# A change to a kernel

A Trainium2 kernel in raw Bass. Each change is traced through the code before it is run; then its result is given, and at the end why.

## The inputs

From the reference program:

~~~python
kernel_name = 'mk_flamingo_gated_d4_seqx_r4_ddd3a8'
~~~

The reference program's inputs, by name, type and shape:

~~~text
x: float32 [4, 512, 256]
ctx_512: float32 [4, 64, 128]
g_xattn: float32 [4]
g_ffn: float32 [4]
L0_xattn_Wk: float32 [256, 256]
L0_xattn_bk: float32 [256]
L0_xattn_Wq: float32 [256, 256]
L0_xattn_bq: float32 [256]
L0_xattn_Wv: float32 [256, 256]
L0_xattn_bv: float32 [256]
L0_xattn_Wck: float32 [128, 256]
L0_xattn_bck: float32 [256]
L0_xattn_Wcq: float32 [256, 256]
L0_xattn_bcq: float32 [256]
L0_xattn_Wcv: float32 [128, 256]
L0_xattn_bcv: float32 [256]
L0_xattn_Wp: float32 [256, 256]
L0_xattn_bp: float32 [256]
L0_ffn_W_fc: float32 [1024, 256]
L0_ffn_b_fc: float32 [1024]
L0_ffn_A_fc: float32 [16, 256]
L0_ffn_B_fc: float32 [1024, 16]
L0_ffn_W_proj: float32 [256, 1024]
L0_ffn_b_proj: float32 [256]
L0_ffn_A_proj: float32 [16, 1024]
L0_ffn_B_proj: float32 [256, 16]
L1_xattn_Wq: float32 [256, 256]
L1_xattn_Wkv: float32 [512, 128]
L1_xattn_Wo: float32 [256, 256]
L1_ffn_W_in: float32 [256, 1024]
L1_ffn_b_in: float32 [1024]
L1_ffn_W_out: float32 [1024, 256]
L1_ffn_b_out: float32 [256]
L2_xattn_Wq: float32 [256, 256]
L2_xattn_bq: float32 [256]
L2_xattn_Wk: float32 [128, 256]
L2_xattn_bk: float32 [256]
L2_xattn_Wv: float32 [128, 256]
L2_xattn_bv: float32 [256]
L2_ffn_w_g: float32 [256, 8]
L2_ffn_c_fc: float32 [8, 256, 1024]
L2_ffn_c_proj: float32 [8, 1024, 256]
L3_xattn_ln1_g: float32 [256]
L3_xattn_ln1_b: float32 [256]
L3_xattn_ln2_g: float32 [256]
L3_xattn_ln2_b: float32 [256]
L3_xattn_a1_wq: float32 [16, 256, 32]
L3_xattn_a1_wk: float32 [16, 256, 32]
L3_xattn_a1_wv: float32 [16, 256, 32]
L3_xattn_a1_li1_w: float32 [512, 256]
L3_xattn_a1_li1_b: float32 [256]
L3_xattn_a1_lnx_g: float32 [256]
L3_xattn_a1_lnx_b: float32 [256]
L3_xattn_a1_lny_g: float32 [256]
L3_xattn_a1_lny_b: float32 [256]
L3_xattn_a1_ln3_g: float32 [256]
L3_xattn_a1_ln3_b: float32 [256]
L3_xattn_a1_li2_w: float32 [256, 1024]
L3_xattn_a1_li2_b: float32 [1024]
L3_xattn_a1_li3_w: float32 [1024, 256]
L3_xattn_a1_li3_b: float32 [256]
L3_xattn_a2_wq: float32 [16, 256, 32]
L3_xattn_a2_wk: float32 [16, 128, 32]
L3_xattn_a2_wv: float32 [16, 128, 32]
L3_xattn_a2_li1_w: float32 [512, 256]
L3_xattn_a2_li1_b: float32 [256]
L3_xattn_a2_lnx_g: float32 [256]
L3_xattn_a2_lnx_b: float32 [256]
L3_xattn_a2_lny_g: float32 [128]
L3_xattn_a2_lny_b: float32 [128]
L3_xattn_a2_ln3_g: float32 [256]
L3_xattn_a2_ln3_b: float32 [256]
L3_xattn_a2_li2_w: float32 [256, 1024]
L3_xattn_a2_li2_b: float32 [1024]
L3_xattn_a2_li3_w: float32 [1024, 256]
L3_xattn_a2_li3_b: float32 [256]
L3_ffn_gate_w: float32 [16, 256]
L3_ffn_gate_bias: float32 [16]
L3_ffn_gate_proj: float32 [16, 352, 256]
L3_ffn_up_proj: float32 [16, 352, 256]
L3_ffn_down_proj: float32 [16, 256, 352]
L3_ffn_shared_gate_w: float32 [704, 256]
L3_ffn_shared_up_w: float32 [704, 256]
L3_ffn_shared_down_w: float32 [256, 704]
~~~

## The kernel

This version passes the check below. Parts that the changes do not touch are left out, as marked.

~~~python
import concourse.bass as bass
from concourse import mybir
from contextlib import ExitStack
F32 = mybir.dt.float32
U32 = mybir.dt.uint32
BF16 = mybir.dt.bfloat16
ALU = mybir.AluOpType
ACT = mybir.ActivationFunctionType
AX, AXY = mybir.AxisListType.X, mybir.AxisListType.XY
RMAX = bass.bass_isa.ReduceOp.max
P = 128
B, T, C = 4, 512, 256
# ... lines 13 to 19 left out
D0, D3 = 16, 32
SLOT = 32
G = H * SLOT // P
# ... lines 23 to 31 left out
PACKS = {
    "w0a": dict(wq=2 * 512, wk=2 * 512, wv=2 * 256, wcq=2 * 256, wck=256, wcv=256, wp=2 * 256,
                bq=4, bk=4, bcq=2, bck=2),
    "w0f": dict(wfc=2 * FF, wproj=FC * 256, bfc=FC),
    "w1a": dict(wq=2 * 256, wk=256, wv=256, wo=2 * 256),
    "w1f": dict(winT=FC * 256, wout=FC * 256, bin=FC),
    "w2a": dict(wq=2 * 256, wk=256, wv=256, bq=2, bk=2, wg=2 * E2),
    "w3a": dict(wq=2 * 512, wk=2 * 512, wv=2 * 512, li1=4 * 256, li2=2 * FF, li3=FC * 256,
                xg=2, xb=2, yg=2, yb=2, g3=2, b3=2, bh=FC),
    "w3b": dict(wq=2 * 512, wk=512, wv=512, li1=4 * 256, li2=2 * FF, li3=FC * 256,
                xg=2, xb=2, yg=1, yb=1, g3=2, b3=2, bh=FC),
    "w3g": dict(gw=2 * E3),
# ... lines 44 to 56 left out
def program(nc, x_in, ctxT_in, ctx_in, gates_in, packs_in, lora_in, rows_in, e2_in, e3_in,
            slots2, yslots2, slots3, yslots3, out):
    ctx = ExitStack()
    with ctx:
        def sems(stage, names):
            return dict(**{n: ctx.enter_context(nc.semaphore(f"{stage}_{n}")) for n in names.split()})
        LAY, at = {}, 0
        regions = [("X", NT * C), ("rows", NROWS),
# ... lines 65 to 67 left out
                   ("qT", 4 * T), ("kT", 4 * T), ("V", QT * 512), ("y", QT * 512), ("spare", 1024),
                   ("xn", QT * C), ("xT", KC * T), ("yT", KC * T), ("Pr", 2 * 1024), ("PT", 2 * 1024),
                   ("kv", 10368), ("wa", width("w0a") + width("w0f") + width("w1a")), ("wf", 2 * 2048 + FC)]
        for name, n in regions:
            LAY[name] = (at, n)
            at += n
        arena = ctx.enter_context(nc.sbuf_tensor("arena", [P, at], F32))
# ... lines 75 to 85 left out
        def region(name, off=0, n=None):
            a, size = LAY[name]
            n = size - off if n is None else n
            assert off + n <= at - a
            return arena[:, a + off:a + off + n]
        def view(name, pattern, start=0, cols=None, **k):
            return region(name, start, cols).rearrange(pattern, **k)
        PS = ctx.enter_context(nc.psum_tensor("PS", [P, 8, 512], F32))
# ... lines 94 to 105 left out
        qT = view("qT", "p (k n) -> p k n", n=T)
        kT = view("kT", "p (k n) -> p k n", n=T)
        hT = arena[:, LAY["qT"][0]:LAY["qT"][0] + FC * T].rearrange("p (k n) -> p k n", n=T)
# ... lines 109 to 112 left out
        turned2 = region("rows", L3ROWS, 4 * 256)
        xn_of = [xn, view("rows", "p (t c) -> p t c", L3ROWS + 4 * C, QT * C, c=C)]
        row = {n: region("rows", i * C, C) for i, n in enumerate(ROWS)}
        gbias = region("rows", len(ROWS) * C, E3)
        def pack_views(names, start, name):
            off = start
            res = {}
            for pk in names:
                d = {}
                for k, n in PACKS[pk].items():
                    d[k] = region(name, off, n)
                    off += n
                res[pk] = dict(**d)
            return res
        W = pack_views(["w0a", "w0f", "w1a"], 0, "wa")
        W.update(pack_views(["w1f"], 0, "wf"))
        W.update(pack_views(["w2a"], 0, "kv"))
        W3_OFF = width("w2a") + 64
        W.update(pack_views(["w3a", "w3b", "w3g"], W3_OFF, "kv"))
        KV3_OFF = W3_OFF + width("w3a") + width("w3b") + width("w3g")
        win = region("Pr", 0, 2 * FF)
        def kv_views(name, off, d):
            nch, heads = H * d // P, P // (2 * d)
            w = T + H * d
            both = region(name, off, B * w).rearrange("p (b w) -> p b w", b=B)
            kb = both[:, :, 0:T].rearrange("p b (c h n) -> p c b h n", c=nch, h=heads)
            vb = both[:, :, T:w].rearrange("p b (r e) -> p b r e", r=H // 2)
            off += B * w
            mine = region(name, off, w)
            keys, vals = mine[:, 0:T].rearrange("p (c n) -> p c n", c=nch), mine[:, T:w]
            return dict(k=kb, v=vb, d=d, nch=nch, heads=heads, both=both, mine=mine, keys=keys, vals=vals), off + w
# ... lines 144 to 150 stand in the diff
        assert o1 + KC * T + 768 <= 10368
        ctxdup = region("ctx", 0, B * 2 * TC).rearrange("p (b j n) -> p b j n", b=B, j=2)
        ctxT = region("ctx", B * 2 * TC, B * TC)
        so = [0]
        def scratch(n):
            so[0] += n
            assert so[0] <= LAY["small"][1], so[0]
            return small[:, so[0] - n:so[0]]
        stats = scratch(QT * 6)
        mv = scratch(QT * 2)
        rstd = scratch(QT)
        varp = scratch(QT)
        nmax = scratch(64)
        rsum = scratch(64)
        rrec = scratch(64)
        amax = scratch(16)
        mhalf = scratch(4)
        em = scratch(2)
# ... lines 169 to 174 stand in the diff
        cround = scratch(1)
        wcomb = scratch(NT * NX3)
        aw = scratch(3 * 16)
        ax = scratch(16)
        mv3 = mv.rearrange("p (t k) -> p t k", k=2)
        ld = sems("ld", "zeroed x ctx small w0a w0f w1a w1f w2a w3a w3b w3g stored ctx3 rows")
        cst = sems("const", "step ready masks shifted packed")
        norm = sems("norm", "var rstd biased")
        xf = sems("features", "xn_ready xT_psum xT_act xT_dve")
        N_L01, N_D, N_E, N_F, N_CTX, N_G, N_H = 0, 12, 16, 20, 24, 25, 49
        J_D, J_E, J_F, J_G, J_H = 12, 16, 20, 24, 40
        class Chain:
            def __init__(self, eng, sem, base=0, it=None, per=0):
                self.eng, self.sem, self.base, self.it, self.per, self.n = eng, sem, base, it, per, 0
            def value(self, n):
                return self.base + (n if self.it is None else self.it * self.per + n)
            def mark(self, ins):
                ins.then_inc(self.sem, 1)
                self.n += 1
                return self.n
            def wait(self, n):
                self.eng.wait_ge(self.sem, self.value(n))
            def link(self, ins):
                self.wait(self.mark(ins))
            def close(self):
                assert self.it is None or self.n == self.per, f"{self.sem}: {self.n} steps, {self.per} said"
            def after(self, iterations=1):
                return self.base + self.n * iterations
# ... lines 203 to 264 left out
        def dve_context(v, s, kv, bk, bv, tmp, ch):
            for c in range(kv["nch"]):
                v.wait_ge(s["kv_psum"], c + 1)
                src = PS[:, c, 0:B * TC].rearrange("p (b n) -> p b n", b=B)
                for x in range(kv["heads"]):
                    dst, mask = kv["k"][:, c, :, x, :], (group16, group32)[kv["d"] // 32][:, x:x + 1]
# ... lines 271 to 275 left out
            for b in range(B):
                v.wait_ge(s["kv_psum"], kv["nch"] + b + 1)
                src = PS[:, 4 + b, 0:H * kv["d"]]
                if bv is not None:
                    t = tmp[:, b * H * kv["d"]:(b + 1) * H * kv["d"]]
                    ch.link(nc.vector.tensor_tensor(t, src, bv, ALU.add))
                    src = t
                vb = kv["v"][:, b].rearrange("p r (j e) -> p r j e", j=2)
                for j in range(2):
                    nc.vector.tensor_scalar(
                        vb[:, :, j, :], src.rearrange("p (r j e) -> p r j e", j=2, e=kv["d"])[:, :, j, :],
                        half[:, j:j + 1], None, ALU.mult).then_inc(s["kv_ready"], 1)
        half = region("in64")
        def kv_count(kv):
            return kv["nch"] * kv["heads"] + B * 2
        STEPS = [(g, t) for g in range(G) for t in range(QT)]
        NS = len(STEPS) * 4
        SELF_SEMS = ("proj_psum proj_act proj_dve scores nmax probs pT_psum pT_act pT_dve rrec av raw")
        def widths(t, causal):
            return (list(range(t + 1)), (t + 1) * P) if causal else (list(range(t, QT)), T)
        def span(kt, causal):
            return (kt * P, T) if causal else (0, (kt + 1) * P)
        def turned(kt, causal):
            lo, hi = span(kt, causal)
            n = (hi - lo) // P
            home = turned2 if n == 2 and causal else BYLEN[n]
            return home.rearrange("p (h q) -> p h q", h=4)
        def per_chunk(cfg):
            return SLOT // cfg["d"]
        def chunk_of(cfg, g):
# ... lines 306 to 315 stand in the diff
            c, rest = divmod(h, P // cfg["d"])
            return (c * QT + t) * (P // cfg["d"]) + rest
        def sums_of(cfg, c):
            n = QT * 4 * per_chunk(cfg)
            return slice(c * n, (c + 1) * n)
        def ring_of(cfg):
            ring, at_step = [], []
            for g, t in STEPS:
                mine = []
                for i, kt in enumerate(widths(t, cfg["causal"])[0]):
                    masked = not cfg["causal"] and kt == t
                    mine.append((len(ring), "d" if masked or i % 2 == 0 else "a", kt))
                    ring.append(mine[-1][1])
                c, p = chunk_of(cfg, g)
                out = None
                if t == QT - 1 and p == per_chunk(cfg) - 1:
                    out = (len(ring), c)
                    ring.append("d")
                at_step.append((mine, out))
            return ring, at_step
        def upto(e, ring, r):
            return ring[:r + 1].count(e)
        def outs_of(cfg):
            return [out_[0] for _, out_ in ring_of(cfg)[1] if out_ is not None]
        def y_done(cfg, it, c):
            return tally(cfg, it, "pT_dve", upto("d", ring_of(cfg)[0], outs_of(cfg)[c]))
        def projections(cfg):
            return [("k", c) for c in range(cfg["nq"])] + [("v", t) for t in range(QT)] + [("q", c) for c in range(cfg["nq"])]
        def first_q(cfg):
            return cfg["nq"] + QT
        def by_engine(cfg, e):
            return [e in cfg["evac"][what] for what, _ in projections(cfg)]
        def counts(cfg):
            ring = ring_of(cfg)[0]
            return dict(proj_psum=len(projections(cfg)), proj_act=sum(by_engine(cfg, "a")),
# ... lines 351 to 362 left out
                    if on_a[i - 2]:
                        pe.wait_ge(s["proj_act"], tally(cfg, it, "proj_act", sum(on_a[:i - 1])))
                    if on_d[i - 2]:
                        pe.wait_ge(s["proj_dve"], tally(cfg, it, "proj_dve", sum(on_d[:i - 1])))
                for k in range(KC):
                    if what == "v":
                        ins = nc.tensor.matmul(PS[:, 6 + i % 2, 0:nv], cfg["xkv"][:, k, c * P:(c + 1) * P],
                                               cfg["wv"][:, k * nv:(k + 1) * nv], start=k == 0, stop=k == KC - 1)
                    else:
                        w = cfg["w" + what][:, k * nk + c * P:k * nk + (c + 1) * P]
                        src = cfg["xq"] if what == "q" else cfg["xkv"]
                        ins = nc.tensor.matmul(PS[:, 6 + i % 2, :], w, src[:, k, :], start=k == 0, stop=k == KC - 1)
                ins.then_inc(s["proj_psum"], 1)
        def pe_self(pe, s, it, cfg, ring_free=None):
            on_a, on_d = by_engine(cfg, "a"), by_engine(cfg, "d")
            pe.wait_ge(s["proj_act"], tally(cfg, it, "proj_act", sum(on_a)))
            pe.wait_ge(s["proj_dve"], tally(cfg, it, "proj_dve", sum(on_d)))
            ring, at_step = ring_of(cfg)
            def free_bank(r):
                if r >= 3:
                    if ring[r - 3] == "a":
                        pe.wait_ge(s["pT_act"], tally(cfg, it, "pT_act", upto("a", ring, r - 3)))
                    else:
                        pe.wait_ge(s["pT_dve"], tally(cfg, it, "pT_dve", upto("d", ring, r - 3)))
            for n in range(len(STEPS) + 1):
                if n < len(STEPS):
                    g, t = STEPS[n]
                    kts, w = widths(t, cfg["causal"])
# ... lines 391 to 399 stand in the diff
                    if cfg["causal"]:
                        for hh in range(4):
                            nc.tensor.matmul(PS[:, hh, t * P:w], ident16[:, :], causal16[:, :], start=False, stop=True
                                             ).then_inc(s["scores"], 1)
                if n >= 1:
                    m = n - 1
                    g, t = STEPS[m]
                    mine, out_ = at_step[m]
                    pe.wait_ge(s["probs"], tally(cfg, it, "probs", m * 4 + 4))
                    if m == 0 and ring_free is not None:
                        ring_free()
                    for r, e, kt in mine:
                        free_bank(r)
                        for hh in range(4):
                            ins = nc.tensor.transpose(PS[:, 4 + r % 3, hh * P:(hh + 1) * P],
                                                      PRB[(m * 4 + hh) % 6][:, kt * P:(kt + 1) * P], ident)
                        ins.then_inc(s["pT_psum"], 1)
                    if t == QT - 1:
                        last = mine[-1][0]
                        pe.wait_ge(s["pT_act"], tally(cfg, it, "pT_act", upto("a", ring, last)))
                        pe.wait_ge(s["pT_dve"], tally(cfg, it, "pT_dve", upto("d", ring, last)))
                        c, p = chunk_of(cfg, g)
                        if p == 0 and c >= 1:
                            pe.wait_ge(s["raw"], tally(cfg, it, "raw", c))
                        order = range(QT) if cfg["causal"] else range(QT - 1, -1, -1)
                        for i, kt in enumerate(order):
                            lo, hi = span(kt, cfg["causal"])
                            for hh in range(4):
                                h = head_of(cfg, g, hh)[2]
                                at_ = strip_of(cfg, h)
                                ins = nc.tensor.matmul(PS[at_:at_ + SLOT, 7, lo:hi], cfg["values"](kt, h),
                                                       turned(kt, cfg["causal"])[:, hh, :], start=p == 0 and i == 0,
# ... lines 432 to 441 left out
        def turn_copy(cfg, r, kt, t):
            lo, _ = span(kt, cfg["causal"])
            return (turned(kt, cfg["causal"])[:, :, t * P - lo:(t + 1) * P - lo],
                    PS[:, 4 + r % 3, :].rearrange("p (h q) -> p h q", h=4))
        def act_project(act, s, it, cfg):
            for i, (what, c) in enumerate(projections(cfg)):
                if "a" in cfg["evac"][what]:
                    act.wait_ge(s["proj_psum"], tally(cfg, it, "proj_psum", i + 1))
                    cfg["act_" + what](c, 6 + i % 2).then_inc(s["proj_act"], 1)
        def act_self(act, s, it, cfg):
            ring, at_step = ring_of(cfg)
            def exp(n, hh):
                g, t = STEPS[n]
                w = widths(t, cfg["causal"])[1]
                m = n * 4 + hh
# ... lines 457 to 459 left out
                col = sum_col(cfg, t, head_of(cfg, g, hh)[2])
                nc.scalar.activation(PRB[m % 6][:, 0:w], PS[:, hh, 0:w], ACT.Exp, bias=nmax[:, m:m + 1],
                                     accum_out=rsum[:, col:col + 1]).then_inc(s["probs"], 1)
            def turn(n, first, count):
                t = STEPS[n][1]
                mine = [x for x in at_step[n][0] if x[1] == "a"]
                for r, _, kt in mine[first:first + count]:
                    act.wait_ge(s["pT_psum"], tally(cfg, it, "pT_psum", r + 1))
                    to, of = turn_copy(cfg, r, kt, t)
                    nc.scalar.activation(to, of, ACT.Copy).then_inc(s["pT_act"], 1)
            for n in range(len(STEPS) + 1):
                for half in range(2):
                    if n < len(STEPS):
                        exp(n, 2 * half)
                        exp(n, 2 * half + 1)
                    if n >= 1:
                        turn(n - 1, half, 1)
                if n >= 1 and at_step[n - 1][1] is not None:
                    c = at_step[n - 1][1][1]
                    act.wait_ge(s["av"], tally(cfg, it, "av", c + 1))
                    nc.scalar.activation(qT[:, c, :], PS[:, 7, :], ACT.Copy).then_inc(s["raw"], 1)
        def dve_project(v, s, it, cfg):
            for i, (what, c) in enumerate(projections(cfg)):
                if "d" in cfg["evac"][what]:
                    v.wait_ge(s["proj_psum"], tally(cfg, it, "proj_psum", i + 1))
                    cfg["dve_" + what](c, 6 + i % 2).then_inc(s["proj_dve"], 1)
        def dve_self(v, s, it, cfg, ch, between=None):
            ring, at_step = ring_of(cfg)
            def top(n, hh):
                w = widths(STEPS[n][1], cfg["causal"])[1]
                m = n * 4 + hh
                v.wait_ge(s["scores"], tally(cfg, it, "scores", m + 1))
                nc.vector.tensor_reduce(nmax[:, m:m + 1], PS[:, hh, 0:w], AX, ALU.max, negate=True
                                        ).then_inc(s["nmax"], 1)
            def turn(n, first, count):
                t = STEPS[n][1]
                mine = [x for x in at_step[n][0] if x[1] == "d"]
                for r, _, kt in mine[first:first + count]:
# ... lines 498 to 505 left out
            for n in range(len(STEPS) + 1):
# ... lines 507 to 509 left out
                if n >= 1:
                    turn(n - 1, 0, 1)
# ... lines 512 to 514 left out
                if n >= 1:
                    turn(n - 1, 1, 3)
# ... lines 517 to 519 left out
                    if out_ is not None:
# ... lines 521 to 531 left out
                        nc.vector.tensor_tensor(qT[:, c, :], qT[:, c, :], PS[:, 4 + r % 3, :], ALU.mult
# ... lines 533 to 540 left out
        def pT_of(kv, r):
            c, rest = divmod(r, P // (2 * kv["d"]))
            half, slot = divmod(rest, kv["heads"] // 2)
            return region(("PT", "y")[half], (c * kv["heads"] // 2 + slot) * T, T)
        def keys_of(kv, b, rows, c):
            if b is None:
                return kv["keys"][rows, c, :]
            return kv["k"][rows, c, b].rearrange("p h n -> p (h n)")
# ... lines 549 to 558 left out
        def pe_cross_scores(pe, s, it, cfg, b, t):
# ... lines 560 to 565 left out
            for c in range(kv["nch"]):
                for half in range(2):
                    rows = slice(64 * half, 64 * half + 64)
                    ins = nc.tensor.matmul(PS[:, 2 * (t % 2) + half, c * per:(c + 1) * per],
                                           cfg["q"][rows, c, t * P:(t + 1) * P], keys_of(kv, b, rows, c),
# ... lines 571 to 584 left out
        def pe_cross_values(pe, s, it, cfg, b):
# ... lines 586 to 589 left out
            pairs, rows = P // (2 * d), 2 * d
            for c in range(nch):
                for i in range(pairs):
                    r = c * pairs + i
                    ins = nc.tensor.matmul(PS[rows * i:rows * (i + 1), av_bank(kv, c), :],
                                           values_of(kv, b, slice(r * rows, (r + 1) * rows)),
# ... lines 596 to 603 left out
        def act_cross_q(act, s, it, cfg):
            kv = cfg["kv"]
            n4 = 4 // kv["nch"]
            for c in range(kv["nch"]):
                if cfg["q_on"][c] == "a":
                    act.wait_ge(s["q_psum"], it * 4 + (c + 1) * n4)
                    nc.scalar.activation(cfg["q"][:, c, :], PS[:, 8 - kv["nch"] + c, :], ACT.Copy, scale=cfg["scale"]
                                         ).then_inc(s["q"], n4)
        def act_cross_probs(act, s, it):
# ... lines 613 to 617 left out
            for t in range(QT):
                if t + 1 < QT:
                    exp(t + 1)
                for i in range(2):
                    act.wait_ge(s["pT_psum"], (it * QT + t) * 2 + i + 1)
                    to = region(("PT", "y")[i], 0, 4 * T).rearrange("p (r n) -> p r n", r=4)[:, :, t * P:(t + 1) * P]
                    nc.scalar.activation(to, PS[:, 4 + i, :].rearrange("p (r n) -> p r n", r=4), ACT.Copy
                                         ).then_inc(s["pT"], 1)
        def act_cross_shares(act, s, it, cfg):
            n4 = 4 // cfg["kv"]["nch"]
            for c in range(cfg["kv"]["nch"]):
                act.wait_ge(s["share_psum"], it * 4 + (c + 1) * n4)
                nc.scalar.activation(share_of(c), PS[:, c, :], ACT.Copy).then_inc(s["share"], n4)
# ... lines 631 to 641 left out
        def dve_cross_q(v, s, it, cfg):
            kv = cfg["kv"]
            nch, n4 = kv["nch"], 4 // kv["nch"]
            for c in range(nch):
                if cfg["q_on"][c] == "d":
                    v.wait_ge(s["q_psum"], it * 4 + (c + 1) * n4)
                    of = PS[:, 8 - nch + c, :]
                    if cfg["bq"] is not None:
                        ins = nc.vector.tensor_scalar(cfg["q"][:, c, :], of, cfg["bq"][:, c:c + 1], cfg["scale"],
                                                      ALU.add, ALU.mult)
                    else:
                        ins = nc.vector.tensor_scalar(cfg["q"][:, c, :], of, cfg["scale"], None, ALU.mult)
# ... lines 654 to 666 left out
        def dve_cross_shares(v, s, it, cfg, ch, mine):
# ... lines 668 to 670 left out
            for half in range(2):
                ins = nc.vector.reciprocal(
                    rrec.rearrange("p (t c x h) -> p t c x h", t=QT, c=nch, x=2)[:, :, :, half, :],
                    rsum.rearrange("p (t x c h) -> p t x c h", t=QT, c=nch, x=2)[:, :, half, :, :])
# ... lines 675 to 680 left out
        def dve_cross_y(v, s, it, cfg, ch):
            kv = cfg["kv"]
            n4 = 4 // kv["nch"]
            for c in range(kv["nch"]):
                v.wait_ge(s["av"], it * 4 + (c + 1) * n4)
                v.wait_ge(s["share"], it * 4 + (c + 1) * n4)
                if cfg["adds"]:
                    ch.link(nc.vector.tensor_tensor(share_of(c), PS[:, av_bank(kv, c), :], share_of(c), ALU.mult))
                    ins = nc.vector.tensor_tensor(qT[:, c, :], qT[:, c, :], share_of(c), ALU.add)
                else:
                    ins = nc.vector.tensor_tensor(qT[:, c, :], PS[:, av_bank(kv, c), :], share_of(c), ALU.mult)
                ins.then_inc(s["y"], n4)
        OUT_SEMS = "out_psum res"
        def pe_out(s, cfg, bank0=0):
            nch = cfg["nch"]
            for t in range(QT):
                for c in range(nch):
                    ins = nc.tensor.matmul(PS[:, bank0 + t // 2, (t % 2) * C:(t % 2 + 1) * C], qT[:, c, t * P:(t + 1) * P],
# ... lines 699 to 711 left out
        def dve_residual(v, s, it, b, bank0, gate, bias, ch, src=None):
            if bias is not None:
                xr = X[:, bass.ds(b * QT, QT), :]
                ch.link(nc.vector.scalar_tensor_tensor(out=xr, in0=bias.unsqueeze(1).to_broadcast([P, QT, C]), scalar=gate,
# ... lines 716 to 746 left out
        def act_gelu(act, s, it, cfg):
            for f in range(FC):
                act.wait_ge(s["h_psum"], it * FC + f + 1)
                nc.scalar.activation(hT[:, f, :], PS[:, f % 4, :], ACT.Gelu, bias=cfg["b1"][:, f:f + 1]).then_inc(s["h"], 1)
# ... lines 751 to 757 left out
        lora = arena[0:RANK, LAY["Pr"][0]:LAY["Pr"][0] + 2 * (FF + C)]
# ... lines 759 to 775 left out
        def plain_copy_act():
            nc.scalar.activation(xT[:, 0, :], PS[:, 6, :], ACT.Copy).then_inc(xf["xT_act"], 1)
# ... lines 778 to 781 left out
        def scaled_copies(g, bb, g2=None, b2=None):
            def a():
                ins = nc.scalar.activation(xT[:, 0, :], PS[:, 6, :], ACT.Identity, bias=bb[:, 0:1], scale=g[:, 0:1])
                if g2 is not None:
                    ins = nc.scalar.activation(xT2[:, 0, :], PS[:, 6, :], ACT.Identity, bias=b2[:, 0:1],
                                               scale=g2[:, 0:1])
                ins.then_inc(xf["xT_act"], 1)
            def d():
                ins = nc.vector.tensor_scalar(xT[:, 1, :], PS[:, 7, :], g[:, 1:2], bb[:, 1:2], ALU.mult, ALU.add)
                if g2 is not None:
                    ins = nc.vector.tensor_scalar(xT2[:, 1, :], PS[:, 7, :], g2[:, 1:2], b2[:, 1:2],
                                                  ALU.mult, ALU.add)
                ins.then_inc(xf["xT_dve"], 1)
            return a, d
        w0, w0f, w1, w3, w3b = W["w0a"], W["w0f"], W["w1a"], W["w3a"], W["w3b"]
        V0 = region("V", 0, QT * H * SLOT).rearrange("p (t h x e) -> p t h x e", t=QT, h=H // 2, x=2)
        V3 = region("V", 0, QT * H * D3).rearrange("p (t c) -> p t c", t=QT)
        wq0, wk0 = region("spare", T, 2 * C), w0["wq"][:, 0:2 * C]
        b0qk = region("wa", width("w0a") - 12, 8)
        def pe_shift():
            nc.tensor.matmul(PS[:, 3, 0:8], region("shift"), b0qk, start=True, stop=True).then_inc(cst["shifted"], 1)
        def dve_biases(v, ch):
            v.wait_ge(cst["shifted"], 1)
            ch.link(nc.vector.tensor_copy(bqm[:, 4:8], PS[:, 3, 1:8:2]))
            nc.vector.tensor_scalar(bqm[:, 0:4:2], w0["bq"][:, 0:4:2], D0 ** -0.5, None, ALU.mult)
            nc.vector.tensor_scalar(bqm[:, 1:4:2], bqm[:, 4:6], D0 ** -0.5, None, ALU.mult)
            nc.vector.tensor_tensor(bk0, w0["bk"][:, 0:4:2], bqm[:, 6:8], ALU.add).then_inc(cst["masks"], 1)
        def q0_on_act(c, bank):
            for p in range(2):
# ... lines 811 to 818 stand in the diff
            for x in range(2):
                ins = nc.vector.tensor_tensor(V0[:, t, :, x, x * D0:(x + 1) * D0], of[:, :, x, :], bias[:, :, x, :],
                                              ALU.add)
# ... lines 822 to 837 stand in the diff
        c0f = dict(w1=w0f["wfc"], w2=w0f["wproj"], b1=w0f["bfc"],
                  copy_x_act=plain_copy_act, copy_x_dve=plain_copy_dve)
        c1c = dict(kv=kv1, norm=True, wq=w1["wq"], bq=None, scale=D0 ** -0.5, q=q1, q_on="da", adds=False,
                  copy_x_act=plain_copy_act, copy_x_dve=plain_copy_dve)
        c1o = dict(nch=2, wo=w1["wo"])
        s0k, s1k = sems("kv0", "kv_psum kv_ready"), sems("kv1", "kv_psum kv_ready")
        ss, sc_, so_, sf = (sems("self", SELF_SEMS), sems("cross", CROSS_SEMS), sems("outproj", OUT_SEMS),
                            sems("ffn", FFN_SEMS))
        sq = sems("quant", "lora_psum folded amax all w1scale w1")
        gate_ready = sems("gate", "ready")["ready"]
        dve_step = sems("dve", "step")["step"]
        done = sems("done", "stages")["stages"]
        STAGE = {n: i + 1 for i, n in enumerate("l01 l1ffn l2a route2 l2moe l3a route3".split())}
        sd = sems("l1ffn", "win_psum win_act win_dve amax amax_all scale xq_act xq h_psum h hq_act hq out_psum "
                           "used")
        w1f = W["w1f"]
        Hall = arena[:, LAY["kv"][0]:LAY["kv"][0] + FC * B * T].rearrange("p (f n) -> p f n", f=FC)
        assert FC * B * T <= LAY["kv"][1] + LAY["wa"][1]
        def rows_of(b):
            return bass.ds(b * T, T)
        OUT1 = (4, 0)
        def pe_l1ffn(pe):
            s = sd
            pe.wait_ge(sq["w1"], 2)
            pe.wait_ge(done, STAGE["l01"])
            for k in range(KC):
                for f in range(FC):
                    ins = nc.tensor.transpose(PS[:, 2 * k + f // 4, (f % 4) * P:(f % 4 + 1) * P],
                                              w1f["winT"][:, f * C + k * P:f * C + (k + 1) * P], ident)
# ... lines 867 to 889 left out
        def act_l1ffn(act):
            s = sd
            act.wait_ge(s["win_psum"], 1)
            nc.scalar.activation(win[:, 0:FF], PS[:, 0:2, :].rearrange("p a n -> p (a n)"), ACT.Copy
                                 ).then_inc(s["win_act"], 1)
            with act.Fori(0, B) as b:
                act.wait_ge(xf["xT_psum"], XT(b + J_D))
                nc.scalar.activation(XNT[:, 0, rows_of(b)], PS[:, 6, :], ACT.Copy).then_inc(xf["xT_act"], 1)
            act.wait_ge(s["scale"], 1)
            act.wait_ge(xf["xT_act"], J_D + B)
            act.wait_ge(xf["xT_dve"], J_D + B)
            with act.Fori(0, B) as b:
                for k in range(KC):
                    ins = nc.scalar.activation(XNT[:, k, rows_of(b)], XNT[:, k, rows_of(b)], ACT.Identity, bias=cround,
                                               scale=ax[:, 11:12])
                ins.then_inc(s["xq_act"], 1)
            with act.Fori(0, B) as b:
                for f in range(FC):
                    act.wait_ge(s["h_psum"], b * FC + f + 1)
                    nc.scalar.activation(Hall[:, f, rows_of(b)], PS[:, f % 4, :], ACT.Gelu, bias=w1f["bin"][:, f:f + 1]
                                         ).then_inc(s["h"], 1)
            act.wait_ge(s["scale"], 2)
            for b in range(B):
                for f in range(FC):
# ... lines 914 to 918 left out
                    nc.scalar.activation(hT[:, f, :], Hall[:, f, b * T:(b + 1) * T], ACT.Identity, bias=cround,
                                         scale=ax[:, 15:16]).then_inc(s["hq_act"], 1)
# ... lines 921 to 927 left out
        def dve_scale(v, i, ch):
# ... lines 929 to 933 left out
            nc.vector.reciprocal(ax[:, c + 3:c + 4], ax[:, c + 2:c + 3]).then_inc(sd["scale"], 1)
        def dve_l1ffn(v, base):
            s = sd
            v.memset(scratch(1), 0.0).then_inc(s["h"], 4)
# ... lines 938 to 989 left out
            v.memset(scratch(1), 0.0).then_inc(done, 1)
# ... lines 991 to 997 left out
        def pe_l2a(pe):
# ... lines 999 to 1008 left out
            with pe.Fori(0, B) as b:
# ... lines 1010 to 1016 left out
                for t in range(QT):
                    for c in range(KC):
                        ins = nc.tensor.matmul(PS[:, 0, t * TC:(t + 1) * TC], qT[:, c, t * P:(t + 1) * P],
# ... lines 1020 to 1027 left out
                for t in range(QT):
                    half_rows = slice(TC * (t % 2), TC * (t % 2) + TC)
# ... lines 1030 to 1032 left out
        def act_l2a(act):
            s = s2
            with act.Fori(0, B) as b:
# ... lines 1036 to 1040 left out
                nc.scalar.activation(pT2, PS[:, 1, 0:2 * P], ACT.Copy).then_inc(s["pT"], 1)
        def dve_l2a(v, base):
# ... lines 1043 to 1055 left out
            def batch_row(b, ch, last=False):
# ... lines 1057 to 1059 left out
                for c in range(KC):
                    v.wait_ge(s["q_psum"], b * KC + c + 1)
                    nc.vector.tensor_scalar(qT[:, c, :], PS[:, 6 + c, :], w2["bq"][:, c:c + 1], None, ALU.add
# ... lines 1063 to 1088 left out
            v.memset(scratch(1), 0.0).then_inc(done, 1)
# ... lines 1090 to 1100 left out
        def logits2():
            return dict(keep=XN, xts=[(xT, xT_other)[b % 2] for b in range(B)], w=w2["wg"], e=E2, lg=lg2,
                        j0=J_F, n0=N_F, r0=0)
        def logits3():
            return dict(keep=XN3, xts=[XNT[:, :, b * T:(b + 1) * T] for b in range(B)], w=W["w3g"]["gw"], e=E3,
# ... lines 1106 to 1125 left out
        def act_logits(act, cfg):
            for b in range(B):
# ... lines 1128 to 1130 left out
                nc.scalar.activation(cfg["xts"][b][:, 0, :], PS[:, (6, 2)[b % 2], :], ACT.Copy).then_inc(xf["xT_act"], 1)
# ... lines 1132 to 1170 left out
        def temp(n):
            tcut[0] += n
            assert tcut[0] <= 4096 - NT * E3
# ... lines 1174 to 1177 left out
        def dve_route2(v, base):
# ... lines 1179 to 1240 left out
            for name, n in (("copied", 1), ("o_psum", 1)):
                V.memset(scratch(1), 0.0).then_inc(s[name], n)
            V.memset(scratch(1), 0.0).then_inc(done, 1)
            return ch.after()
        def dve_route3(v, base):
# ... lines 1246 to 1250 left out
            V.memset(scratch(1), 0.0).then_inc(s["extra"], 1)
# ... lines 1252 to 1332 left out
            V.memset(scratch(1), 0.0).then_inc(s["copied"], 3)
            V.memset(scratch(1), 0.0).then_inc(s["acc"], 4)
            V.memset(scratch(1), 0.0).then_inc(s["used"], 1)
            V.memset(scratch(1), 0.0).then_inc(done, 1)
# ... lines 1337 to 1366 left out
        yk = [view("V", "p (t c) -> p t c", 0, NT * C, c=C),
              view("qT", "p (t c) -> p t c", 0, NT * C, c=C)]
# ... lines 1369 to 1371 left out
        def sp_moe2(sp):
# ... lines 1373 to 1378 left out
            def rows(e):
# ... lines 1380 to 1382 left out
            with sp.Fori(0, E2 // 2 - 1) as ep:
                for i in range(2):
                    rows(ep * 2 + (i + 1))
# ... lines 1386 to 1388 left out
            rows(E2 - 1)
# ... lines 1390 to 1469 left out
        def dve_combine2(v):
# ... lines 1471 to 1482 left out
            v.memset(scratch(1), 0.0).then_inc(done, 1)
# ... lines 1484 to 1557 left out
        wbuf3 = [cut3(W3X) for _ in range(3)]
        xs3 = [cut3(ST3 * C).rearrange("p (t c) -> p t c", c=C) for _ in range(3)]
        xsT3 = [cut3(KC * BN).rearrange("p (k n) -> p k n", k=KC) for _ in range(3)]
        ys3 = [cut3(ST3 * C) for _ in range(3)]
        hid3 = [cut3(BN) for _ in range(3)]
        assert off3[0] <= KV3_OFF - width("w3g")
# ... lines 1564 to 1567 left out
        def sp_moe3(sp):
            s = s3m
            def rows(j, i):
                sp.dma_start(xs3[i], batch_rows(slots3, j)).then_inc(s[f"x{i}"], 16)
            sp.wait_ge(s["scattered"], TOPK3 * NT * 16)
            for i in range(3):
                rows(i, i)
            with sp.Fori(1, NB3 // 3) as jj:
                for i in range(3):
                    sp.wait_ge(s["xT_psum"], jj * 3 + (i - 2))
                    rows(jj * 3 + i, i)
# ... lines 1579 to 1665 left out
        carrier3 = scratch(1)
# ... lines 1667 to 1675 left out
            def store(j, i):
                pool.wait_ge(s["copied"], j + 4)
                pool.dma_start(batch_rows(yslots3, j), ys3[i].rearrange("p (t c) -> p t c", c=C)
                               ).then_inc(s[f"y{i}_stored"], 16)
            pool.wait_ge(s["slots"], 2)
            for i in range(3):
                weights(i, i)
            pool.wait_ge(ld["zeroed"], 48)
            pool.wait_ge(xf["xn_ready"], J_H + B)
            for k in range(TOPK3):
                for t in range(NT):
                    at_ = bass.IndirectOffsetOnAxis(ap=slot_of3[:, k * NT + t:k * NT + t + 1], axis=0)
                    nc.gpsimd.indirect_dma_start(out=slots3, out_offset=at_, in_=XN3[:, t, :], in_offset=None
                                                 ).then_inc(s["scattered"], 16)
            with pool.Fori(1, NB3 // 3) as jj:
                for i in range(3):
                    store(jj * 3 + (i - 3), i)
                    weights(jj * 3 + i, i)
            for i in range(3):
                store(NB3 - 3 + i, i)
            for i in range(3):
                pool.wait_ge(s[f"y{i}_stored"], NB3 // 3 * 16)
            for q in range(B):
                for k in range(TOPK3):
                    for t in range(q * QT, (q + 1) * QT):
                        at_ = bass.IndirectOffsetOnAxis(ap=slot_of3[:, k * NT + t:k * NT + t + 1], axis=0)
                        nc.gpsimd.indirect_dma_start(out=yk3[:, k, t, :], out_offset=None, in_=yslots3, in_offset=at_
                                                     ).then_inc(s[f"gathered{q}"], 16)
# ... lines 1704 to 1710 stand in the diff
        c3f = dict(w1=w3["li2"], w2=w3["li3"], b1=w3["bh"], copy_x_act=ca, copy_x_dve=cd)
        ca, cd = scaled_copies(w3b["xg"], w3b["xb"])
        c3c = dict(kv=kv3, norm=True, wq=w3b["wq"], bq=None, scale=D3 ** -0.5, q=qT, q_on="dada", adds=False,
                  copy_x_act=ca, copy_x_dve=cd)
        c3p = dict(nch=4, wo=w3b["li1"])
        ca, cd = scaled_copies(w3b["g3"], w3b["b3"])
        c3g = dict(w1=w3b["li2"], w2=w3b["li3"], b1=w3b["bh"], copy_x_act=ca, copy_x_dve=cd)
        ctok = region("ctx", 0, B * CC).rearrange("p (b c) -> p b c", b=B)
        ctx3 = xT.rearrange("p k n -> p (k n)")[:, 0:B * 2 * TC]
        def pe_context3(pe):
            pe.wait_ge(ld["w3b"], 16)
            pe.wait_ge(s3k["tok"], 1)
            for b in range(B):
                ins = nc.tensor.transpose(PS[:, 0, b * P:(b + 1) * P], xn[:, b, 0:CC], ident)
            ins.then_inc(s3k["xT_psum"], 1)
            pe_context(pe, s3k, kv3, w3b["wk"], w3b["wv"], ctx3.rearrange("p (b j n) -> p b j n", b=B, j=2)[:, :, 0, :],
                       lambda b: ctx3[:, b * P:(b + 1) * P], lambda: pe.wait_ge(s3k["xT"], 1))
            pe.wait_ge(s3k["kv_ready"], kv_count(kv3))
        def dve_context3(v, base):
            ch = Chain(v, dve_step, base)
            v.wait_ge(ld["ctx3"], 16)
            dve_norm(ch, N_CTX, lambda t: ctok[:, t, :], lambda t: xn[:, t, 0:CC]).then_inc(s3k["tok"], 1)
            v.wait_ge(s3k["xT_psum"], 1)
            v.wait_ge(ld["w3b"], 16)
            nc.vector.tensor_scalar(ctx3, PS[:, 0, :], w3b["yg"][:, 0:1], w3b["yb"][:, 0:1], ALU.mult, ALU.add
                                    ).then_inc(s3k["xT"], 1)
            dve_context(v, s3k, kv3, None, None, None, ch)
            return ch.after()
# ... lines 1739 to 1741 left out
        def dve_add(v, s, it, bank0, terms, bias, ch):
            ch.link(nc.vector.tensor_tensor(xo, terms[0], bias.unsqueeze(1).to_broadcast([P, QT, C]), ALU.add))
            for x in terms[1:]:
                ch.link(nc.vector.tensor_tensor(xo, xo, x, ALU.add))
            for i in range(2):
                v.wait_ge(s["out_psum"], it * 2 + i + 1)
                prod = PS[:, bank0 + i, :].rearrange("p (t c) -> p t c", t=2)
                tiles = slice(2 * i, 2 * i + 2)
# ... lines 1750 to 1752 left out
        def dve_l3a(v, base):
# ... lines 1754 to 1794 left out
            v.wait_ge(ld["rows"], 16)
# ... lines 1796 to 1803 left out
            v.memset(scratch(1), 0.0).then_inc(done, 1)
# ... lines 1805 to 1814 left out
        def _(sp):
# ... lines 1816 to 1818 left out
            sp.dma_start(region("rows", 0, L3ROWS), every[0:L3ROWS].partition_broadcast(P)).then_inc(ld["small"], 16)
# ... lines 1820 to 1833 left out
            sp.dma_start(region("rows", L3ROWS), every[L3ROWS:NROWS].partition_broadcast(P)).then_inc(ld["rows"], 16)
# ... lines 1835 to 1837 left out
            for name in ("w3a", "w3b", "w3g"):
                sp.dma_start(region("kv", off, width(name)), packs_in[name]).then_inc(ld[name], 16)
                off += width(name)
            sp.wait_ge(done, STAGE["route2"])
            sp_moe2(sp)
            sp.dma_start(ctok, ctx_in.rearrange("p (b c) -> p b c", b=B)).then_inc(ld["ctx3"], 16)
            sp.wait_ge(done, STAGE["route3"])
            sp_shared3(sp)
            sp_moe3(sp)
            for q in range(B):
                sp.wait_ge(s3m["acc"], 4 + 2 * NT + (q + 1) * TOPK3)
                sp.dma_start(out[q * T:(q + 1) * T, :].rearrange("(t p) c -> p t c", p=P), X[:, q * QT:(q + 1) * QT, :]
                             ).then_inc(ld["stored"], 16)
            sp.wait_ge(ld["stored"], B * 16)
        @block.gpsimd
        def _(pool):
            g = nc.gpsimd
            n = [0]
            def link(ins):
                n[0] += 1
                ins.then_inc(cst["step"], 1)
                pool.wait_ge(cst["step"], n[0])
            def select(out, pattern, op, fill, base, mult):
                return g.affine_select(out=out, in_=out, compare_op=op, fill=fill, base=base, pattern=pattern,
                                       channel_multiplier=mult)
            g.memset(ident, 0.0)
            g.memset(region("causal"), 0.0)
            g.memset(mhalf, -0.5)
# ... lines 1866 to 1871 stand in the diff
            g.iota(spare_u[:, :], pattern=[[P, 2 * NT]], base=S2, channel_multiplier=1)
            for name in ("ones", "later", "upto", "in16", "in64", "lower"):
                last = g.memset(region(name), 1.0)
            link(last)
            link(select(ident, [[-1, P]], ALU.not_equal, 1.0, 0, 1))
            link(select(region("causal"), [[-1, P]], ALU.is_ge, NEG, 0, 1))
            link(select(region("later"), [[-1, P]], ALU.is_gt, 0.0, 0, 1))
            link(select(region("upto"), [[1, P]], ALU.is_ge, 0.0, 0, -1))
            for name, w in (("in16", 16), ("in64", 64)):
                link(select(region(name), [[-w, P // w]], ALU.is_ge, 0.0, 0, 1))
                link(select(region(name), [[w, P // w]], ALU.is_ge, 0.0, w - 1, -1))
            g.tensor_copy(ident16[:, :], ident)
            g.tensor_copy(causal16[:, :], region("causal"))
            link(select(region("shift"), [[1, P]], ALU.not_equal, 1.0, -D0, -1))
            select(view("lower", "p (i j) -> p i j", i=E3), [[1, E3], [-1, E3]], ALU.is_gt, 0.0, 0, 0
                   ).then_inc(cst["ready"], 1)
            pool.wait_ge(ld["w0a"], 16)
            for to, of in ((wq0, w0["wq"]), (wk0, w0["wk"])):
                to = to.rearrange("p (k h x e) -> p k h x e", k=4, h=4, x=2)
                of = of.rearrange("p (k x h s) -> p k x h s", k=4, x=2, h=4)
                for x in range(2):
                    last = g.tensor_copy(to[:, :, :, x, :], of[:, :, x, :, 0:D0])
                link(last)
            g.memset(carrier3, 0.0).then_inc(cst["packed"], 1)
            pool.wait_ge(sq["amax"], 1)
            link(g.partition_all_reduce(amax[:, 2:4], amax[:, 0:2], P, RMAX))
            g.tensor_copy(amax[:, 6:8], amax[:, 2:4]).then_inc(sq["all"], 1)
            def quantise_w1():
# ... lines 1900 to 1951 left out
        def _(pe):
# ... lines 1953 to 2070 left out
        def _(act):
# ... lines 2072 to 2131 left out
        def _(v):
# ... lines 2133 to 2138 left out
            ch.link(nc.vector.tensor_reduce(group32, group16.rearrange("p (y z) -> p y z", z=2), AX, ALU.add))
# ... lines 2140 to 2149 left out
            for op, (first, second), (op0, op1) in (("scale", (None, ROUND), (ALU.mult, ALU.add)),
                                                    ("clip", (ROUND, 127.0), (ALU.subtract, ALU.min)),
                                                    ("back", (-128.0, None), (ALU.max, ALU.mult))):
                for i, w in enumerate((w0f["wfc"], w0f["wproj"])):
                    inv, sc = amax[:, 8 + i:9 + i], amax[:, 4 + i:5 + i]
                    ins = nc.vector.tensor_scalar(w, w, inv if op == "scale" else first, sc if op == "back" else second,
# ... lines 2156 to 2236 left out
            v.memset(scratch(1), 0.0).then_inc(done, 1)
# ... lines 2238 to 2252 left out
def kernel(**inputs):
# ... lines 2254 to 2262 left out
    def slots(w):
        z = np.zeros(w.shape[:-1] + (H, SLOT), w.dtype)
        z[..., :D0] = w.reshape(w.shape[:-1] + (H, D0))
        return z.reshape(w.shape[:-1] + (H * SLOT,))
# ... lines 2267 to 2292 left out
    rows = [x0["bv"], x0["bcv"], x0["bp"], f0["b_proj"], f1["b_out"], x2["bv"], x3["ln1_g"], x3["ln1_b"],
# ... lines 2294 to 2302 left out
    for i in range(2):
        part = slice(i * I3, (i + 1) * I3)
        e3.append(expert3(f3["shared_gate_w"][part], f3["shared_up_w"][part], f3["shared_down_w"][:, part]))
    arrays = {
# ... lines 2307 to 2311 left out
        "rows": np.concatenate(rows)[None],
# ... lines 2313 to 2318 left out
    scratch = [nc.dram_tensor(name, (n, C), F32, kind="Internal").ap()
# ... lines 2320 to 2322 left out
    program(nc, ap["x"], ap["ctxT"], ap["ctx"], ap["gates"], {k: ap[k] for k in packs}, ap["lora"], ap["rows"],
            ap["e2"], ap["e3"], *scratch, out)
    r = run_bass_kernel_spmd(nc, [arrays], core_ids=[0])
    return r.results[0]["out"].reshape(B, T, C)
~~~

## The check

Each version is built for the chip and then run in the instruction-level simulator with its race detector on. The run must end, and the outputs must be finite and agree with the reference within bounds. A version can fail by a data race, a semaphore race, a deadlock, NaN or inf, wrong values, a read of memory that it has not written, or a refusal by the build. The simulator fills memory that was never written with NaN and refuses most reads of bytes that still belong to an earlier tile.

## Change 1, to the kernel above

~~~diff
--- before.py
+++ after.py
@@ -144,7 +144,7 @@
         kv0, o1 = kv_views("kv", 0, D0)
         kv1, o1 = kv_views("kv", o1, D0)
         kv3, o3 = kv_views("kv", KV3_OFF, D3)
-        assert LAY["kv"][0] + o3 <= at, (LAY["kv"][0] + o3, at)
+        assert LAY["kv"][0] + o3 + 4 * T <= at, (LAY["kv"][0] + o3, at)
         q1 = region("kv", o1, KC * T).rearrange("p (c n) -> p c n", c=KC)
         folds = [region("kv", o1 + KC * T, 512), region("kv", o1 + KC * T + 512, 256), region("kT", 2 * T, 512)]
         folds3 = [region("xT", 0, 512), region("xT", 512, 256), region("kT", 2 * T, 512)]
@@ -169,6 +169,7 @@
         parity = scratch(2)
         group16 = scratch(4)
         group32 = scratch(2)
+        nothing = scratch(1)
         bqm = scratch(8)
         bk0 = scratch(2)
         carrier = scratch(1)
@@ -306,10 +307,12 @@
             return g // per_chunk(cfg), g % per_chunk(cfg)
         def head_of(cfg, g, hh):
             c, turn = chunk_of(cfg, g)
+            strip = (0, 2, 1, 3)[hh]
+            rows = slice(64 * (strip // 2), 64 * (strip // 2) + 64)
             if per_chunk(cfg) == 1:
-                return c, c, 4 * c + hh
-            half = (hh % 2) ^ turn
-            return 2 * c + half, c, 8 * c + 4 * half + hh
+                return qT[rows, c, :], cfg["keys"][strip % 2][rows, c, :], 4 * c + strip
+            half = (strip % 2) ^ turn
+            return qT[rows, 2 * c + half, :], cfg["keys"][strip % 2][rows, c, :], 8 * c + 4 * half + strip
         def strip_of(cfg, h):
             return h * cfg["d"] % P // SLOT * SLOT
         def sum_col(cfg, t, h):
@@ -391,9 +394,8 @@
                     for hh in range(4):
                         if n >= 1:
                             pe.wait_ge(s["probs"], tally(cfg, it, "probs", (n - 1) * 4 + hh + 1))
-                        rows = slice(SLOT * hh, SLOT * hh + SLOT)
-                        qc, kc, _ = head_of(cfg, g, hh)
-                        ins = nc.tensor.matmul(PS[:, hh, 0:w], qT[rows, qc, t * P:(t + 1) * P], kT[rows, kc, 0:w],
+                        q, k, _ = head_of(cfg, g, hh)
+                        ins = nc.tensor.matmul(PS[:, hh, 0:w], q[:, t * P:(t + 1) * P], k[:, 0:w],
                                                start=True, stop=not cfg["causal"])
                         if not cfg["causal"]:
                             ins.then_inc(s["scores"], 1)
@@ -811,8 +813,14 @@
                 ins = nc.scalar.activation(qT[:, 2 * c + p, :], PS[:, bank, :], ACT.Identity,
                                            bias=bqm[:, 2 * c + p:2 * c + p + 1], scale=em[:, p:p + 1])
             return ins
+        keys0 = [kT[:, 0:2, :], kT[:, 2:4, :]]
+        odd3 = arena[:, LAY["kv"][0] + o3:LAY["kv"][0] + o3 + 4 * T].rearrange("p (c n) -> p c n", c=4)
+        keys3 = [kT, odd3]
         def k0_on_dve(c, bank):
-            return nc.vector.tensor_scalar(kT[:, c, :], PS[:, bank, :], bk0[:, c:c + 1], None, ALU.add)
+            for x in range(2):
+                ins = nc.vector.tensor_scalar(keys0[x][:, c, :], PS[:, bank, :], bk0[:, c:c + 1], group32[:, x:x + 1],
+                                              ALU.add, ALU.mult)
+            return ins
         def v0_on_dve(t, bank):
             of = PS[:, bank, 0:C].rearrange("p (h x e) -> p h x e", x=2, e=D0)
             bias = row["b0v"].rearrange("p (h x e) -> p h x e", x=2, e=D0)
@@ -822,16 +830,19 @@
             return ins
         def value0(kt, h):
             return V0[:, kt, h // 2, h % 2, :]
-        def q3_on_dve(c, bank):
-            return nc.vector.tensor_scalar(qT[:, c, :], PS[:, bank, :], D3 ** -0.5, None, ALU.mult)
+        def q3_on_act(c, bank):
+            return nc.scalar.activation(qT[:, c, :], PS[:, bank, :], ACT.Copy, scale=D3 ** -0.5)
         def k3_on_act(c, bank):
-            return nc.scalar.activation(kT[:, c, :], PS[:, bank, :], ACT.Copy)
+            return nc.scalar.activation(keys3[0][:, c, :], PS[:, bank, :], ACT.Identity, bias=nothing,
+                                        scale=group32[:, 0:1])
+        def k3_on_dve(c, bank):
+            return nc.vector.tensor_scalar(keys3[1][:, c, :], PS[:, bank, :], group32[:, 1:2], None, ALU.mult)
         def v3_on_dve(t, bank):
             return nc.vector.tensor_copy(V3[:, t, :], PS[:, bank, :])
         def value3(kt, h):
             return V3[:, kt, h * D3:(h + 1) * D3]
         c0s = dict(after=None, nq=2, nch=2, d=D0, causal=True, wq=wq0, wk=wk0, wv=w0["wv"], xq=xT, xkv=xT,
-                   evac=dict(q="a", k="d", v="d"), act_q=q0_on_act, dve_k=k0_on_dve,
+                   evac=dict(q="a", k="d", v="d"), keys=keys0, act_q=q0_on_act, dve_k=k0_on_dve,
                    dve_v=v0_on_dve, values=value0, shares=region("spare", 0, T), copy_x_act=plain_copy_act, copy_x_dve=plain_copy_dve)
         c0c = dict(kv=kv0, norm=False, wq=w0["wcq"], bq=w0["bcq"], scale=D0 ** -0.5, q=kT, q_on="dd", adds=True)
         c0o = dict(nch=2, wo=w0["wp"])
@@ -1704,7 +1715,8 @@
         s3k = sems("kv3", "tok xT_psum xT kv_psum kv_ready")
         ca, cd = scaled_copies(w3["xg"], w3["xb"], w3["yg"], w3["yb"])
         c3s = dict(after=c0s, nq=4, nch=4, d=D3, causal=False, wq=w3["wq"], wk=w3["wk"], wv=w3["wv"], xq=xT, xkv=xT2,
-                   evac=dict(q="d", k="a", v="d"), dve_q=q3_on_dve, act_k=k3_on_act, dve_v=v3_on_dve,
+                   evac=dict(q="a", k="ad", v="d"), act_q=q3_on_act, act_k=k3_on_act,
+                   dve_k=k3_on_dve, dve_v=v3_on_dve, keys=keys3,
                    values=value3, shares=region("xT", 0, T), copy_x_act=ca, copy_x_dve=cd)
         c3o = dict(nch=4, wo=w3["li1"])
         ca, cd = scaled_copies(w3["g3"], w3["b3"])
@@ -1866,6 +1878,7 @@
             g.memset(zeros[:, :], 0.0)
             g.memset(region("shift"), 0.0)
             g.memset(cround, ROUND)
+            g.memset(nothing, 0.0)
             g.memset(region("V"), 0.0)
             g.iota(batch_u[:, :], pattern=[[1, NB3]], base=0, channel_multiplier=0)
             g.iota(lane_u[:, :], pattern=[[0, 1]], base=0, channel_multiplier=1)
~~~

### Trace

1. The diff, hunk by hunk.
- The size assert gains `4 * T` after `o3`.
- `nothing = scratch(1)` adds one column of `small`.
- `head_of` returns a 64-row slice of `qT`, a 64-row slice of `cfg["keys"][strip % 2]`, and a head number, with strips in the order 0, 2, 1, 3.
- The score matmul in `pe_self` uses those slices into banks 0 to 3.
- `keys0` splits `kT` into chunks 0:2 and 2:4. `odd3` is 2048 arena columns at kv + `o3`, and `keys3 = [kT, odd3]`. `k0_on_dve` becomes two writes.
- Layer 3's q moves to ACT (`q3_on_act`), and k goes to both engines (`k3_on_act`, `k3_on_dve`).
- `c0s` gains `keys`. `c3s` has `evac=dict(q="a", k="ad", v="d")`.
- Pool memsets `nothing`.

2. Does `odd3` fit?
w3a is 3072 + 1024 + 2048 + 2048 + 12 + 8 = 8212, with FC = 8. w3b is 1024 + 512 + 512 + 1024 + 2048 + 2048 + 18 = 7186. w2a is 1028 + 2·E2 and w3g is 2·E3. So KV3_OFF = 1028 + 64 + 8212 + 7186 + 2·E2 + 2·E3 = 16490 + 2(E2 + E3). The kv3 views take 5 · 1024 = 5120, giving o3 = 21610 + 2(E2 + E3). With 2048 more the end is 23658 + 2(E2 + E3).
The space from kv on is 10368 + (4108 + 4104 + 1536) + 4104 = 24220. The margin is 562 columns (2248 bytes per partition) less 2(E2 + E3). It holds while E2 + E3 is at most 281. The two constants are not printed, but such expert counts would be implausible.

3. Who else owns those columns?
`odd3` starts near offset 11290 past the start of `wa`, which is about 1540 into `wf`. That held `w1f`, used in the layer 1 FFN. `Hall` ends at 16384 from kv, below it. The moe3 buffers are asserted to end at `KV3_OFF - width("w3g")`, also below. The moe2 buffers and some views are left out, so nothing more can be said of them. PE matmuls complete in program order, so the first `proj_psum` of layer 3 also follows any older PE read of that place.

4. Do the masks pick the right strip?
The printed reduction is `tensor_reduce(group32, group16.rearrange("p (y z) -> p y z", z=2), AX, ALU.add)`. `dve_context` uses the same columns for two 32-row heads in each 64 rows, so `group32[:, x]` is 1 where (p // 32) % 2 == x.
For hh = 0, strip 0 gives rows 0:64 and keys[0], so rows 0:32 remain. For hh = 1, strip 2 gives rows 64:128 and keys[0], leaving 64:96. For hh = 2, strip 1 gives rows 0:64 and keys[1], leaving 32:64. For hh = 3, strip 3 leaves 96:128. The other 32 rows multiply finite q by zero, so the products equal the old 32-row ones.

5. Head numbers in layer 0.
For turn 0 the old heads were hh 0..3 → 0, 5, 2, 7. The new order is strips 0, 2, 1, 3 → 0, 2, 5, 7, the same set. For turn 1 the old set was 4, 1, 6, 3, and the new one is 4, 6, 1, 3. The output strips from `strip_of` remain distinct, at 0, 32, 64, 96 in some order. `sum_col`, `values` and `strip_of` all take `head_of(...)[2]`, and `nmax` goes by m on both engines. The values stay consistent.

6. Is `kT[:, 2:4]` free in layer 0?
`folds` and `folds3` both name `region("kT", 2 * T, 512)`. The users are left out. In layer 3 `kT` chunk 2, with the same fold bytes, is already live from its projection through the scores of g = 2, so a fold in the shared self code before then would have broken there. That makes a use outside self likely, though no printed line proves it.
The FFN's `hT` covers `kT` too. PE reads it before the next projections, and DVE writes only after `proj_psum`.

7. New operands and their first writers.
`nothing` is memset by Pool beside `cround`, before the linked instructions and `cst["ready"]`. ACT reads it only in layer 3, after many chained waits. `group32` is linked on DVE in the setup, as `k0_on_dve` needs, and it reaches ACT through DVE → PE → `proj_psum`. Both new ACT forms are legal: Identity with pointer bias and scale, and Copy with an immediate. The slack of `small` is not printed; growth is one column.

8. Semaphore counts with k = "ad".
Layer 3 projections: i = 0..3 k, 4..7 v, 8..11 q. `on_a` is true for 0..3 and 8..11, total 8. `on_d` is true for 0..7, total 8. Both projectors increment once per item.
At i = 2 PE waits `proj_act` for 1 and `proj_dve` for 1, both posted from i = 0. At i = 5 it waits for 4 and 4. At i = 11, `on_a[9]` asks for sum(on_a[:10]) = 6. `pe_self` then waits for 8 and 8. Neither engine waits on the other, so there is no deadlock. The base through `after=c0s` comes from `counts`, whose proj_dve entry is left out.

9. Can two engines be in one PSUM bank?
For k item i, `act_project` does `act.wait_ge(s["proj_psum"], ... i + 1)` and then reads `PS[:, bank, :]` with bank 6 + i % 2. `dve_project` does `v.wait_ge(s["proj_psum"], ... i + 1)` and reads the same `PS[:, bank, :]`.
At i = 0 both are released by the same increment and both read bank 6, all 128 partitions and 512 columns. At i = 1 both read bank 7, and at i = 3 bank 7 again. No semaphore passes between ACT and DVE; only PE waits for both, at i + 2.
The Trainium skill's PSUM page counts ScalarE and VectorE reads of one bank and quadrant at once as `PSUM_COLLISION`, reads against reads included, with wrong data for the readers.

10. Does any line keep them apart?
The old layer 3 had k on ACT alone, with v and q on DVE alone, so each bank had one reader. The printed copies elsewhere keep ACT and DVE apart as well. `scaled_copies` reads bank 6 twice on ACT and bank 7 twice on DVE, and the ring gives each r one engine. The only shared bank is the one in step 9, and no printed line orders it. What remains uncertain is whether the race detector counts two reads as a bank conflict.

11. Remaining places.
In `k0_on_dve` both writes are on the DVE FIFO and the increment sits on the second. Layer 3's q on ACT writes `qT` after `proj_psum`, following PE's last reads of it.

12. Weighing.
Arithmetic, counts and space close. The fault met first is the unordered ACT and DVE reading of banks 6 and 7 for the layer 3 keys, which arises in every iteration. The forecast is a PSUM bank conflict. If the detector ignores two reads, the version should pass, with `odd3` as its riskiest new buffer.

Verdict before the run: it fails with a data race (chance of passing: 42 in 100).

### Result

The version failed with a data race.

~~~text
PsumBankConflict: PSUM bank conflict (core 0): Activation READ(PS) and the earlier DVE READ(PS) both use PSUM bank 6, partitions 0-31, and nothing orders them: the earlier instruction is DVE instruction #1375 and engine Activation is only synchronized with DVE instructions through #1374.
Prior Instruction I-11999 : DVE TensorScalarPtr wait:S[self_proj_psum]>=R[DVE_tmp_11996] out=[dt.float32@arena_set+48416:[[50978, 128], [1, 512]]] in=[dt.float32@PS_set+3072:[[4096, 128], [1, 512]], dt.float32@arena_set+9775:[[50978, 128], [1, 1]]] op0=AluOpType.mult reverse0=False op1=AluOpType.bypass reverse1=False apply_transpose=False is_tensor_scalar_addr=False is_scalar_tensor_tensor=False is_tensor_tensor_scan=False negate_second_output=False  update:S[self_proj_dve]++1
Current Instruction I-8856 : ACT Activation wait:S[self_proj_psum]>=R[Activation_tmp_8853] out=[dt.float32@arena_set+12422:[[50978, 128], [1, 512]]] in=[dt.float32@PS_set+3072:[[4096, 128], [1, 512]], dt.float32@arena_set+9776:[[50978, 128], [1, 1]], dt.float32@arena_set+9774:[[50978, 128], [1, 1]], 0] func=ActivationFunctionType.Identity  update:S[self_proj_act]++1
~~~

## Trying a fix

Step 9 found it: DVE #1375 (I-11999) and ACT I-8856 both read bank 6 for the first layer 3 key chunk, with ACT synchronised only through #1374. A repair can order the two readers of each shared chunk; `dve_project` can wait on `proj_act`.

~~~diff
--- before.py
+++ after.py
@@ -485,4 +485,6 @@
                 if "d" in cfg["evac"][what]:
                     v.wait_ge(s["proj_psum"], tally(cfg, it, "proj_psum", i + 1))
+                    if "a" in cfg["evac"][what]:
+                        v.wait_ge(s["proj_act"], tally(cfg, it, "proj_act", sum(by_engine(cfg, "a")[:i + 1])))
                     cfg["dve_" + what](c, 6 + i % 2).then_inc(s["proj_dve"], 1)
         def dve_self(v, s, it, cfg, ch, between=None):
~~~

For key items 0 to 3 DVE now waits for counts 1 to 4 of `proj_act`, so each bank has one reader at a time. PE already waits for both engines before reusing it, and ACT's projection waits only on PE, so no cycle forms. No count or space changes. The remaining risk is a hidden second fault: a use of `odd3` or of `kT` chunks 2 and 3 in left-out lines, or wrong values. Chance of passing: 85 in 100.

The patched version passed the check.

The pass confirms that ordering the two reads ends the conflict and that no second fault lay behind it in the simulator; the patched version was not run on a chip. The patch cures the fault: DVE's read of a key chunk now follows ACT's completed read. It gives up only the overlap of those two copies and keeps the split. No other printed projection gives one item to both engines.

## Why change 1 failed

The deciding rule is on the Trainium skill's PSUM page: two engines may not touch one bank and 32-partition quadrant at the same time, reads against reads included. A shared wait on the producer puts both readers after the matmul, but does not order them against each other. Before the change one engine alone evacuated each item, so PE's waits sufficed. On a chip, overlapping reads, which a shared release makes likely, raise `PSUM_COLLISION` and mostly return wrong data.

The trace in hindsight. The forecast was right. Step 9 decided it, by finding both engines released at i + 1 onto one bank; step 10 found no ordering line. Two sentences of step 10 are wrong as worded. Before the change each item, not each bank, had one reader: ACT read banks 6 and 7 for the keys and DVE read them for later items, with PE's waits between. "The only shared bank" is too narrow as well: step 9 itself names banks 6 and 7, and DVE's `tensor_reduce` and ACT's `Exp` also read the same score bank, where `Exp` takes the `nmax` column that `tensor_reduce` writes. The widths of step 2 recount to a 562-column margin less 2(E2 + E3), and the waits of step 8 to 1 and 1 at i = 2, 4 and 4 at i = 5, and 6 at i = 11. The first result settles the doubt of steps 10 and 12: two reads do count. The pass of the patched version, which keeps every line of the change and adds one wait, settles for the simulator the fit and prior owners of `odd3` (steps 2, 3), the masks (step 4), the folds in `kT` (step 6), the room in `small` (step 7), the counts with `k="ad"` (step 8) and q on ACT (step 11). Steps 2, 3, 4, 6, 7 and 8 rested partly on left-out lines, and step 6 on a likelihood.

To carry over. When a PSUM evacuation is split so that ScalarE and VectorE each read the same bank and quadrant, check that semaphores order the two reads, since a shared wait on the producer does not and two reads that overlap there collide.
